# Store of the post-aggregation rows to the output: from a conditional path driven by the largest expert count to one plain store per block, with its semaphores and helper tiles

A Trainium2 kernel in raw Bass, reviewed for correctness before it was run.

## The reference

~~~python
import numpy as np
import jax
import jax.numpy as jnp
def _softmax(x, axis=-1):
    return jax.nn.softmax(x, axis=axis)
def _gelu(x):
    return jax.nn.gelu(x, approximate=True)
def _silu(x):
    return jax.nn.silu(x)
def _sigmoid(x):
    return jax.nn.sigmoid(x)
def _layernorm(x, axis=-1, eps=1e-05):
    m = jnp.mean(x, axis=axis, keepdims=True)
    v = jnp.var(x, axis=axis, keepdims=True)
    return (x - m) / jnp.sqrt(v + eps)
def _scatter_add(tgt, idx, src, axis=0):
    return tgt.at[idx].add(src)
def _segment_sum(src, seg, n):
    return jax.ops.segment_sum(src, seg, n)
kernel_name = 'mk_adj_ffn_d1_adj_r2_e00a68'
def setup_inputs(seed: int=0):
    np.random.seed(seed)
    _w = jnp.asarray
    def _rec_inputs():
        import jax
        import jax.numpy as jnp
        _gk = jax.random.key(seed)
        x = -8.776e-05 + 1 * jax.random.normal(jax.random.fold_in(_gk, 1), (10000, 128), jnp.float32)
        _w = (1.0 + jnp.arange(10000, dtype=jnp.float32)) ** (-0.5)
        _w = _w / _w.mean()
        _pij = jnp.clip(0.0008 * _w[:, None] * _w[None, :], 0.0, 1.0)
        _a = jax.random.uniform(jax.random.fold_in(_gk, 2), (10000, 10000)) < _pij
        _a = jnp.logical_or(_a, jnp.eye(10000, dtype=bool))
        _af = _a.astype(jnp.float32)
        _af = _af * jax.random.uniform(jax.random.fold_in(_gk, 3), (10000, 10000), jnp.float32, 0.05, 1)
        adj = _af
        return (x, adj)
    x, adj = _rec_inputs()
    def _L0_gnn_setup():
        import jax, jax.numpy as jnp
        import numpy as np
        N_USER = 10000
        N_ITEM = 10000
        HID = 128
        key = jax.random.key(seed)
        k1, k2, k3, k4, k5, k6, k7 = jax.random.split(key, 7)
        scale = 1.0 / np.sqrt(HID)
        return {'user_feat': jax.random.normal(k1, (N_USER, HID), dtype=jnp.float32), 'item_feat': jax.random.normal(k2, (N_ITEM, HID), dtype=jnp.float32), 'adj': jax.random.uniform(k3, (N_USER, N_ITEM), dtype=jnp.float32), 'W_item': jax.random.uniform(k4, (HID, HID), dtype=jnp.float32, minval=-scale, maxval=scale), 'b_item': jax.random.uniform(k5, (HID,), dtype=jnp.float32, minval=-scale, maxval=scale), 'W_user': jax.random.uniform(k6, (HID, HID), dtype=jnp.float32, minval=-scale, maxval=scale), 'b_user': jax.random.uniform(k7, (HID,), dtype=jnp.float32, minval=-scale, maxval=scale)}
    _L0_gnn_all = _L0_gnn_setup()
    _L0_gnn_in = {k: v for k, v in _L0_gnn_all.items() if k in ('item_feat', 'W_item', 'b_item', 'W_user', 'b_user')}
    del _L0_gnn_all
    def _L0_ffn_setup():
        import math
        import jax, jax.numpy as jnp
        import numpy as np
        CAPACITY_FACTOR = 1.25
        key = jax.random.key(seed)
        ks = jax.random.split(key, 5)
        B, L, D, F, E = (8, 4096, 128, 512, 8)
        h = jax.random.normal(ks[0], (B, L, D), dtype=jnp.float32)
        gate_w = jax.random.normal(ks[1], (D, E), dtype=jnp.float32) * 0.02
        gate_b = jnp.zeros((E,), dtype=jnp.float32)
        w1 = jax.random.normal(ks[2], (E, D, F), dtype=jnp.float32) * (1.0 / math.sqrt(D))
        b1 = jnp.zeros((E, F), dtype=jnp.float32)
        w2 = jax.random.normal(ks[3], (E, F, D), dtype=jnp.float32) * (1.0 / math.sqrt(F))
        b2 = jnp.zeros((E, D), dtype=jnp.float32)
        return {'h': h, 'gate_w': gate_w, 'gate_b': gate_b, 'w1': w1, 'b1': b1, 'w2': w2, 'b2': b2}
    _L0_ffn_all = _L0_ffn_setup()
    _L0_ffn_in = {k: v for k, v in _L0_ffn_all.items() if k in ('gate_w', 'gate_b', 'w1', 'b1', 'w2', 'b2')}
    del _L0_ffn_all
    return {'x': x, 'adj': adj, 'L0_gnn_item_feat': _L0_gnn_in['item_feat'], 'L0_gnn_W_item': _L0_gnn_in['W_item'], 'L0_gnn_b_item': _L0_gnn_in['b_item'], 'L0_gnn_W_user': _L0_gnn_in['W_user'], 'L0_gnn_b_user': _L0_gnn_in['b_user'], 'L0_ffn_gate_w': _L0_ffn_in['gate_w'], 'L0_ffn_gate_b': _L0_ffn_in['gate_b'], 'L0_ffn_w1': _L0_ffn_in['w1'], 'L0_ffn_b1': _L0_ffn_in['b1'], 'L0_ffn_w2': _L0_ffn_in['w2'], 'L0_ffn_b2': _L0_ffn_in['b2']}
def reference(x, adj, L0_gnn_item_feat, L0_gnn_W_item, L0_gnn_b_item, L0_gnn_W_user, L0_gnn_b_user, L0_ffn_gate_w, L0_ffn_gate_b, L0_ffn_w1, L0_ffn_b1, L0_ffn_w2, L0_ffn_b2):
    import jax
    import jax.numpy as jnp
    def _L0_gnn_ref(user_feat, item_feat, adj, W_item, b_item, W_user, b_user):
        import jax, jax.numpy as jnp
        import numpy as np
        N_USER = 10000
        N_ITEM = 10000
        HID = 128
        h = item_feat @ W_item.T + b_item
        b = user_feat @ W_user.T + b_user
        return jax.nn.relu(adj @ h + b)
    def _L0_ffn_ref(h, gate_w, gate_b, w1, b1, w2, b2):
        import math
        import jax, jax.numpy as jnp
        import numpy as np
        CAPACITY_FACTOR = 1.25
        B, L, D = h.shape
        E = gate_w.shape[1]
        T = B * L
        C = max(1, math.ceil(CAPACITY_FACTOR * T / E))
        x = h.reshape(T, D)
        logits = x @ gate_w + gate_b
        probs = jax.nn.softmax(logits, axis=-1)
        idx = jnp.argmax(probs, axis=-1)
        prb = jnp.take_along_axis(probs, idx[:, None], axis=1)[:, 0]
        one_hot = jax.nn.one_hot(idx, E, dtype=jnp.float32)
        pos = (jnp.cumsum(one_hot, axis=0) * one_hot).sum(-1).astype(jnp.int32) - 1
        kept = pos < C
        pos_safe = jnp.where(kept, pos, C)
        buf = jnp.zeros((E, C, D), dtype=h.dtype).at[idx, pos_safe].set(x, mode='drop')
        hmid = jax.nn.relu(jnp.einsum('ecd,edf->ecf', buf, w1) + b1[:, None, :])
        ybuf = jnp.einsum('ecf,efd->ecd', hmid, w2) + b2[:, None, :]
        pos_g = jnp.minimum(pos, C - 1)
        y_tok = ybuf[idx, pos_g] * (prb * kept)[:, None]
        y = y_tok.reshape(B, L, D)
        y = jnp.nan_to_num(y, nan=0.0, posinf=10000.0, neginf=-10000.0)
        return y
    x = x + _L0_gnn_ref(_layernorm(x, axis=-1), L0_gnn_item_feat, adj, L0_gnn_W_item, L0_gnn_b_item, L0_gnn_W_user, L0_gnn_b_user)
    x = x + _L0_ffn_ref(_layernorm(x, axis=-1)[None], L0_ffn_gate_w, L0_ffn_gate_b, L0_ffn_w1, L0_ffn_b1, L0_ffn_w2, L0_ffn_b2)[0]
    return x
_drawn_inputs = setup_inputs
def setup_inputs(seed=0):
    import zlib
    import numpy as np
    out = dict(_drawn_inputs(seed))
    spreads = {'L0_ffn_gate_b': (0.0, 0.1), 'L0_ffn_b1': (0.0, 0.8), 'L0_ffn_b2': (0.0, 0.701)}
    factors = {}
    for name, (base, spread) in spreads.items():
        noise = np.random.default_rng([zlib.crc32(name.encode()), seed]).standard_normal(out[name].shape)
        drawn = base * np.exp(spread * noise) if base else spread * noise
        out[name] = jnp.asarray(drawn.astype(out[name].dtype))
    for name, factor in factors.items():
        out[name] = (out[name] * factor).astype(out[name].dtype)
    return out
~~~

## The kernel before

This version passed the check below.

Parts that the change does not touch are left out, as marked.

~~~python
import concourse.bass as bass
from concourse import mybir
from contextlib import ExitStack
P = 128
T = 10000
N = 10000
D = 128
E = 8
F = 512
FC = F // P
C = 1563
EPS = 1e-5
U = 500
NB = T // U
TP = 125
TJ = U // TP
KT = N // P
REST = N - KT * P
CT = 2
FULL = KT // CT
CHUNKS = FULL + 1
PER_ROW = 26
RAW = 10
SPLIT = 5
AHEAD = 2
ROWS = 112
BLOCKS = 14
CP = ROWS * BLOCKS
GROUPS = [4, 4, 3, 3]
GFIRST = [0, 4, 8, 11]
G = len(GROUPS)
LEAD = 2
DOWN_LAG = 2
W = 132
MEAN, RSTD, PROB, TOKEN = 128, 129, 130, 131
NOWHERE = 1 << 20
IDENT, TRI, ONES, REV, EOFF, TOK0, CONST_W = 0, 128, 256, 384, 416, 448, 452
WIT, WUT, BITEM, ITREST, GATEW, GATEB, BUSER, B1, B2, WEIGHT_W = 0, 128, 256, 384, 400, 408, 440, 441, 473, 481
def build(nc, adj_main, adj_rest, x, item_t, const, weights, w1, w2, out):
    f32, f32r, i32 = mybir.dt.float32, mybir.dt.float32r, mybir.dt.int32
    ALU, ACT, AX = mybir.AluOpType, mybir.ActivationFunctionType, mybir.AxisListType.X
    slots = nc.dram_tensor("slots", (E * CP, W), f32, kind="Internal").ap()
    x_v = x.rearrange("(u p j) d -> u p j d", p=TP, j=TJ)
    out_v = out.rearrange("(u p j) d -> u p j d", p=TP, j=TJ)
    slots_v = slots.rearrange("(e p b) w -> e p b w", e=E, p=ROWS)
    slots_b = slots.rearrange("(e p b) w -> e b p w", e=E, p=ROWS)
    y_all = nc.dram_tensor("y_all", (E, P, CP), f32, kind="Internal").ap()
    def wait_alone(engine, semaphore, value):
        if type(value) is not int:
            engine.compute_val(value)
        engine.wait_ge(consts_in, 32)
        engine.wait_ge(semaphore, value)
    def stream(ctx, cst, wgt):
        def sb(name, shape, dt=f32):
            return ctx.enter_context(nc.sbuf_tensor(name, shape, dt))
        def pb(name, shape):
            return ctx.enter_context(nc.psum_tensor(name, shape, f32))
        def sem(name):
            return ctx.enter_context(nc.semaphore(name))
        h_hi = sb("h_hi", [P, (KT + 1) * D], f32r)
        h_lo = sb("h_lo", [P, (KT + 1) * D], f32r)
        raw = [sb(f"raw{i}", [P, CT * U]) for i in range(RAW)]
        raw_rest = sb("raw_rest", [P, U])
        a_hi = [sb(f"a_hi{i}", [P, CT * U], f32r) for i in range(SPLIT)]
        a_lo = [sb(f"a_lo{i}", [P, CT * U], f32r) for i in range(SPLIT)]
        itm = [sb(f"itm{i}", [P, CT * P]) for i in range(4)]
        fill = sb("fill", [ROWS, W])
        xin = [sb(f"xin{i}", [TP, TJ, D]) for i in range(2)]
        pay = sb("pay", [TP, TJ, W])
        pay_i = pay[:].bitcast(i32)
        st1 = sb("st1", [TP, TJ, 6])
        st2 = sb("st2", [TP, TJ, 6])
        mv1 = sb("mv1", [TP, TJ, 2])
        mv2 = sb("mv2", [TP, TJ, 2])
        std1 = sb("std1", [TP, TJ])
        std2 = sb("std2", [TP, TJ])
        rstd1 = sb("rstd1", [TP, TJ])
        xn1 = sb("xn1", [TP, TJ, D])
        xn2 = sb("xn2", [TP, TJ, D])
        xn1t = sb("xn1t", [P, U])
        xn2t = sb("xn2t", [P, U])
        rt = sb("rt", [P, U])
        eps = sb("eps", [P, 1])
        logit = sb("logit", [TP, TJ, E])
        lmax = sb("lmax", [TP, TJ])
        ex = sb("ex", [TP, TJ, E])
        esum = sb("esum", [TP, TJ])
        rsum = sb("rsum", [TP, TJ])
        prob = sb("prob", [TP, TJ, E])
        cand = sb("cand", [TP, TJ, E])
        cmax = sb("cmax", [TP, TJ])
        onehot = sb("onehot", [TP, TJ, E])
        rowsum = sb("rowsum", [TP, E])
        carry = sb("carry", [TP, E])
        before = sb("before", [TP, TJ, E])
        over = sb("over", [TP, TJ, E])
        where = sb("where", [TP, TJ, E])
        slot = sb("slot", [TP, TJ])
        slot_i = sb("slot_i", [TP, TJ], i32)
        tok = sb("tok", [TP, TJ])
        most = sb("most", [TP, 1])
        most_i = sb("most_i", [TP, 1], i32)
        acc = [pb(f"acc{i}", [P, U]) for i in range(2)]
        ps_r = pb("ps_r", [TP, TJ, D])
        ps_x1 = pb("ps_x1", [P, U])
        ps_x2 = pb("ps_x2", [P, U])
        ps_l = pb("ps_l", [TP, 64])
        ps_h = [pb(f"ps_h{i}", [P, CT * D]) for i in range(2)]
        zeroed, filled, fill_set = sem("zeroed"), sem("filled"), sem("fill_set")
        raw_full = [sem(f"raw_full{i}") for i in range(RAW)]
        rest_full = sem("rest_full")
        itm_full = [sem(f"itm_full{i}") for i in range(4)]
        x_full = [sem(f"x_full{i}") for i in range(2)]
        hi_ready, lo_ready, chunk_done, user_added = sem("hi_ready"), sem("lo_ready"), sem("chunk_done"), sem("user_added")
        h_made, hhi_ready, hlo_ready = sem("h_made"), sem("hhi_ready"), sem("hlo_ready")
        st1_ready, mv1_ready, std1_ready, rstd1_ready = sem("st1_ready"), sem("mv1_ready"), sem("std1_ready"), sem("rstd1_ready")
        xn1_ready, xn1_turned, xn1t_ready = sem("xn1_ready"), sem("xn1_turned"), sem("xn1t_ready")
        relu_ready, relu_turned, x1_ready, x1_stored = sem("relu_ready"), sem("relu_turned"), sem("x1_ready"), sem("x1_stored")
        st2_ready, mv2_ready, std2_ready, rstd2_ready = sem("st2_ready"), sem("mv2_ready"), sem("std2_ready"), sem("rstd2_ready")
        xn2_ready, xn2_turned, xn2t_ready, logits_made = sem("xn2_ready"), sem("xn2_turned"), sem("xn2t_ready"), sem("logits_made")
        route = sem("route")
        shifted_ready, exp_ready, rowsum_ready, counts_made = sem("shifted_ready"), sem("exp_ready"), sem("rowsum_ready"), sem("counts_made")
        slots_ready, scattered = sem("slots_ready"), sem("scattered")
        most_ready, x1_done = sem("most_ready"), sem("x1_done")
        placed, summed, set_up = sem("placed"), sem("summed"), sem("set_up")
        ROUTE_STEPS = 16
        ident = cst[:, IDENT:IDENT + P]
        def blocks(e, body):
            body(0, 0)
            body(1, 1)
            with e.Fori(1, NB // 2) as i:
                body(i * 2, 0)
                body(i * 2 + 1, 1)
        def tiles(c):
            return CT if c < FULL else 1
        def source(c):
            return raw[c % RAW][:] if c < FULL else raw_rest[:]
        block = ctx.enter_context(nc.Block())
        @block.sync
        def _(sp):
            sp.dma_start(cst[:], const).then_inc(consts_in, 16)
            sp.dma_start(wgt[:], weights).then_inc(consts_in, 16)
            def load_item(c):
                if c >= 4:
                    sp.wait_ge(h_made, c - 3)
                sp.dma_start(itm[c % 4][:], item_t[:, c * CT * P:(c + 1) * CT * P]).then_inc(itm_full[c % 4], 16)
            def body(u, par):
                first = type(u) is int and u == 0
                if not (type(u) is int and u < 2):
                    sp.wait_ge(x1_ready, u - 1)
                sp.dma_start(xin[par][:], x_v[u]).then_inc(x_full[par], 16)
                for c in range(FULL):
                    if first:
                        load_item(c)
                    if not (first and c < RAW):
                        sp.wait_ge(lo_ready, u * CHUNKS + (c - RAW + 1))
                    row, at = c * CT // PER_ROW, c * CT % PER_ROW
                    sp.dma_start(raw[c % RAW][:], adj_main[u, row, :, at * U:(at + CT) * U]).then_inc(raw_full[c % RAW], 16)
                    if c == 10:
                        if first:
                            sp.wait_ge(zeroed, 1)
                        else:
                            sp.wait_ge(lo_ready, u * CHUNKS)
                        sp.dma_start(raw_rest[0:REST, :], adj_rest[u, :, :]).then_inc(rest_full, 16)
                    if c == 6 and not (type(u) is int and u < 2):
                        store_x1(u - 2)
                    if first and c % 4 == 3 and c // 4 < E:
                        if c == 3:
                            sp.wait_ge(fill_set, 2)
                        sp.dma_start(slots_v[c // 4], fill[:].unsqueeze(1).to_broadcast([ROWS, BLOCKS, W])).then_inc(filled, 16)
            def store_x1(v):
                wait_alone(sp, most_ready, v + 1)
                sp.wait_ge(consts_in, 32)
                most = sp.value_load(most_i[0:1, 0:1])
                with sp.If(most > C):
                    sp.dma_start(out_v[v], pay[:, :, 0:D]).then_inc(x1_stored, 16)
                    sp.wait_ge(x1_stored, 16)
                    sp.sem_clear(x1_stored)
                sp.sem_inc(x1_done, 1)
            blocks(sp, body)
            sp.dma_start(w1r_0[:], w1[0]).then_inc(w_first, 16)
            sp.dma_start(w2r_0[:], w2[0].rearrange("(f p) d -> p f d", p=P)).then_inc(w_first, 16)
            store_x1(NB - 2)
            store_x1(NB - 1)
            sp.wait_ge(w_first, 32)
        @block.scalar
        def _(act):
            def h_high(c):
                act.wait_ge(h_made, c + 1)
                rows, n, at = (P, CT * D, c * CT * D) if c < FULL else (REST, D, KT * D)
                nc.scalar.activation(h_hi[0:rows, at:at + n], ps_h[c % 2][0:rows, 0:n], ACT.Copy).then_inc(hhi_ready, 1)
            def split_high(u, c):
                if c < FULL:
                    loads = (FULL - c % RAW - 1) // RAW + 1
                    act.wait_ge(raw_full[c % RAW], (u * loads + (c // RAW + 1)) * 16)
                else:
                    act.wait_ge(rest_full, (u + 1) * 16)
                if not (type(u) is int and u == 0 and c < SPLIT):
                    act.wait_ge(chunk_done, u * CHUNKS + (c - SPLIT + 1))
                nc.scalar.activation(a_hi[c % SPLIT][:, 0:tiles(c) * U], source(c), ACT.Copy).then_inc(hi_ready, 1)
            def relu(v, par):
                act.wait_ge(chunk_done, (v + 1) * CHUNKS)
                if not (type(v) is int and v == 0):
                    act.wait_ge(relu_turned, v)
                nc.scalar.activation(rt[:], acc[par][:], ACT.Relu, bias=wgt[:, BUSER:BUSER + 1]).then_inc(relu_ready, 1)
            def std_1(u):
                act.wait_ge(mv1_ready, u + 1)
                nc.scalar.activation(std1[:], mv1[:, :, 1], ACT.Sqrt, bias=eps[0:TP, :]).then_inc(std1_ready, 1)
            def std_2(v):
                act.wait_ge(mv2_ready, v + 1)
                nc.scalar.activation(std2[:], mv2[:, :, 1], ACT.Sqrt, bias=eps[0:TP, :]).then_inc(std2_ready, 1)
            def copy_xn1t(u):
                act.wait_ge(xn1_turned, u + 1)
                if not (type(u) is int and u == 0):
                    act.wait_ge(user_added, u)
                nc.scalar.activation(xn1t[:], ps_x1[:], ACT.Copy).then_inc(xn1t_ready, 1)
            def copy_xn2t(v):
                act.wait_ge(xn2_turned, v + 1)
                if not (type(v) is int and v == 0):
                    act.wait_ge(logits_made, v)
                nc.scalar.activation(xn2t[:], ps_x2[:], ACT.Copy).then_inc(xn2t_ready, 1)
            def exp_(v):
                act.wait_ge(shifted_ready, v + 1)
                nc.scalar.activation(ex[:], logit[:], ACT.Exp).then_inc(exp_ready, 1)
            def body(u, par):
                first = type(u) is int and u == 0
                for c in range(CHUNKS):
                    split_high(u, c)
                    if first and c + 1 < CHUNKS:
                        h_high(c + 1)
                    if c == 3 and not first:
                        relu(u - 1, 1 - par)
                    if c == 13:
                        std_1(u)
                        if not first:
                            std_2(u - 1)
                    if c == 21:
                        copy_xn1t(u)
                    if c == 23 and not first:
                        copy_xn2t(u - 1)
                    if c == 28 and not first:
                        exp_(u - 1)
            act.wait_ge(consts_in, 32)
            act.wait_ge(set_up, 1)
            h_high(0)
            blocks(act, body)
            relu(NB - 1, 1)
            std_2(NB - 1)
            copy_xn2t(NB - 1)
            exp_(NB - 1)
        @block.vector
        def _(dve):
            nc.vector.memset(raw_rest[:], 0.0).then_inc(zeroed, 1)
            nc.vector.memset(eps[:], EPS)
            nc.vector.memset(carry[:], 0.0)
            nc.vector.memset(h_hi[:, KT * D:].bitcast(f32), 0.0)
            nc.vector.memset(h_lo[:, KT * D:].bitcast(f32), 0.0).then_inc(set_up, 1)
            nc.vector.memset(fill[:], 0.0).then_inc(fill_set, 1)
            dve.wait_ge(fill_set, 1)
            nc.vector.memset(fill[:, TOKEN:TOKEN + 1].bitcast(i32), NOWHERE).then_inc(fill_set, 1)
            dve.wait_ge(consts_in, 32)
            nc.vector.tensor_copy(tok[:], cst[0:TP, TOK0:TOK0 + TJ])
            dve.wait_ge(set_up, 1)
            def h_low(c):
                dve.wait_ge(hhi_ready, c + 1)
                rows, n, at = (P, CT * D, c * CT * D) if c < FULL else (REST, D, KT * D)
                nc.vector.tensor_tensor(h_lo[0:rows, at:at + n], ps_h[c % 2][0:rows, 0:n],
                                        h_hi[0:rows, at:at + n].bitcast(f32), ALU.subtract).then_inc(hlo_ready, 1)
            def split_low(u, c):
                dve.wait_ge(hi_ready, u * CHUNKS + (c + 1))
                n = tiles(c) * U
                nc.vector.tensor_tensor(a_lo[c % SPLIT][:, 0:n], source(c), a_hi[c % SPLIT][:, 0:n].bitcast(f32),
                                        ALU.subtract).then_inc(lo_ready, 1)
            def stats_1(u, par):
                dve.wait_ge(x_full[par], (u + (2 - par)) * 8)
                for j in range(TJ):
                    last = nc.vector.bn_stats(st1[:, j, :], xin[par][:, j, :])
                last.then_inc(st1_ready, 1)
                wait_alone(dve, st1_ready, u + 1)
                for j in range(TJ):
                    last = nc.vector.bn_aggr(mv1[:, j, :], st1[:, j, :])
                last.then_inc(mv1_ready, 1)
            def norm_1(u, par):
                dve.wait_ge(std1_ready, u + 1)
                nc.vector.reciprocal(rstd1[:], std1[:]).then_inc(rstd1_ready, 1)
                dve.wait_ge(rstd1_ready, u + 1)
                if not (type(u) is int and u == 0):
                    dve.wait_ge(xn1_turned, u)
                for j in range(TJ):
                    last = nc.vector.tensor_scalar(xn1[:, j, :], xin[par][:, j, :], mv1[:, j, 0:1], rstd1[:, j:j + 1],
                                                   ALU.subtract, ALU.mult)
                last.then_inc(xn1_ready, 1)
            def add_x1(v, par):
                dve.wait_ge(relu_turned, v + 1)
                if not (type(v) is int and v == 0):
                    dve.wait_ge(scattered, v * (16 * TJ))
                    dve.wait_ge(x1_done, v)
                nc.vector.tensor_tensor(pay[:, :, 0:D], ps_r[:], xin[par][:], ALU.add).then_inc(x1_ready, 1)
            def stats_2(v):
                dve.wait_ge(x1_ready, v + 1)
                for j in range(TJ):
                    last = nc.vector.bn_stats(st2[:, j, :], pay[:, j, 0:D])
                last.then_inc(st2_ready, 1)
                wait_alone(dve, st2_ready, v + 1)
                for j in range(TJ):
                    last = nc.vector.bn_aggr(mv2[:, j, :], st2[:, j, :])
                last.then_inc(mv2_ready, 1)
            def norm_2(v):
                dve.wait_ge(std2_ready, v + 1)
                nc.vector.tensor_copy(pay[:, :, MEAN], mv2[:, :, 0])
                nc.vector.reciprocal(pay[:, :, RSTD], std2[:]).then_inc(rstd2_ready, 1)
                dve.wait_ge(rstd2_ready, v + 1)
                if not (type(v) is int and v == 0):
                    dve.wait_ge(xn2_turned, v)
                for j in range(TJ):
                    last = nc.vector.tensor_scalar(xn2[:, j, :], pay[:, j, 0:D], mv2[:, j, 0:1], pay[:, j, RSTD:RSTD + 1],
                                                   ALU.subtract, ALU.mult)
                last.then_inc(xn2_ready, 1)
            def wide(a):
                return a.unsqueeze(2).to_broadcast([TP, TJ, E])
            steps = [0]
            def step(v, instruction):
                steps[0] += 1
                instruction.then_inc(route, 1)
                dve.wait_ge(route, v * ROUTE_STEPS + steps[0])
            def gate_shift(v):
                steps[0] = 0
                dve.wait_ge(logits_made, v + 1)
                gateb = wgt[0:TP, GATEB:GATEB + TJ * E].rearrange("p (j e) -> p j e", e=E)
                step(v, nc.vector.tensor_tensor(logit[:], ps_l[:, 0:TJ * E].rearrange("p (j e) -> p j e", e=E), gateb, ALU.add))
                step(v, nc.vector.reduce_max(lmax[:], logit[:], AX))
                nc.vector.tensor_tensor(logit[:], logit[:], wide(lmax[:]), ALU.subtract).then_inc(shifted_ready, 1)
            def softmax(v):
                dve.wait_ge(exp_ready, v + 1)
                step(v, nc.vector.reduce_sum(esum[:], ex[:], AX))
                step(v, nc.vector.reciprocal(rsum[:], esum[:]))
                step(v, nc.vector.tensor_tensor(prob[:], ex[:], wide(rsum[:]), ALU.mult))
                step(v, nc.vector.reduce_max(pay[:, :, PROB], prob[:], AX))
            def choose(v):
                step(v, nc.vector.tensor_tensor(cand[:], prob[:], wide(pay[:, :, PROB]), ALU.is_equal))
                step(v, nc.vector.tensor_tensor(cand[:], cand[:], cst[0:TP, REV:REV + TJ * E].rearrange("p (j e) -> p j e", e=E), ALU.mult))
                step(v, nc.vector.reduce_max(cmax[:], cand[:], AX))
            def count_rows(v):
                step(v, nc.vector.tensor_tensor(onehot[:], cand[:], wide(cmax[:]), ALU.is_equal))
                nc.vector.reduce_sum(rowsum[:], onehot[:].rearrange("p j e -> p e j"), AX).then_inc(rowsum_ready, 1)
            def place(v):
                dve.wait_ge(counts_made, v + 1)
                step(v, nc.vector.tensor_tensor(before[:, 0, :], ps_l[:, 32:32 + E], carry[:], ALU.add))
                for j in range(1, TJ):
                    step(v, nc.vector.tensor_tensor(before[:, j, :], before[:, j - 1, :], onehot[:, j - 1, :], ALU.add))
            def address(v):
                nc.vector.tensor_tensor(carry[:], carry[:], ps_l[:, 40:40 + E], ALU.add)
                nc.vector.tensor_scalar(over[:], before[:], float(C), float(NOWHERE), ALU.is_ge, ALU.mult)
                step(v, nc.vector.tensor_tensor(where[:], before[:], cst[0:TP, EOFF:EOFF + TJ * E].rearrange("p (j e) -> p j e", e=E), ALU.add))
                step(v, nc.vector.tensor_tensor(where[:], where[:], over[:], ALU.add))
            def slots_of(v):
                nc.vector.tensor_copy(pay_i[:, :, TOKEN], tok[:])
                nc.vector.tensor_scalar(tok[:], tok[:], float(U), None, ALU.add)
                nc.vector.tensor_tensor(where[:], where[:], onehot[:], ALU.mult).then_inc(placed, 1)
                dve.wait_ge(placed, v + 1)
                nc.vector.reduce_sum(slot[:], where[:], AX)
                nc.vector.reduce_max(most[:], carry[:], AX).then_inc(summed, 1)
                dve.wait_ge(summed, v + 1)
                nc.vector.tensor_copy(slot_i[:], slot[:]).then_inc(slots_ready, 1)
                nc.vector.tensor_copy(most_i[:], most[:]).then_inc(most_ready, 1)
                assert steps[0] == ROUTE_STEPS, steps[0]
            def body(u, par):
                first = type(u) is int and u == 0
                for c in range(CHUNKS):
                    split_low(u, c)
                    if first and c + 1 < CHUNKS:
                        h_low(c + 1)
                    if c == 2:
                        stats_1(u, par)
                    if c == 15:
                        norm_1(u, par)
                    if not first:
                        if c == 8:
                            add_x1(u - 1, 1 - par)
                        if c == 10:
                            stats_2(u - 1)
                        if c == 17:
                            norm_2(u - 1)
                        if c == 26:
                            gate_shift(u - 1)
                        if c == 29:
                            softmax(u - 1)
                        if c == 30:
                            choose(u - 1)
                        if c == 31:
                            count_rows(u - 1)
                        if c == 33:
                            place(u - 1)
                        if c == 34:
                            address(u - 1)
                        if c == 35:
                            slots_of(u - 1)
            h_low(0)
            blocks(dve, body)
            add_x1(NB - 1, 1)
            stats_2(NB - 1)
            norm_2(NB - 1)
            gate_shift(NB - 1)
            softmax(NB - 1)
            choose(NB - 1)
            count_rows(NB - 1)
            place(NB - 1)
            address(NB - 1)
            slots_of(NB - 1)
        @block.tensor
        def _(pe):
            def make_h(c):
                if c < FULL:
                    pe.wait_ge(itm_full[c % 4], (c // 4 + 1) * 16)
                if c >= 2:
                    pe.wait_ge(hlo_ready, c - 1)
                for k in range(tiles(c)):
                    rows = P if c < FULL else REST
                    items = itm[c % 4][:, k * P:(k + 1) * P] if c < FULL else wgt[:, ITREST:ITREST + REST]
                    o = ps_h[c % 2][0:rows, k * D:(k + 1) * D]
                    nc.tensor.matmul(o, items, wgt[:, WIT:WIT + D], start=True, stop=False)
                    last = nc.tensor.matmul(o, cst[:, ONES:ONES + rows], wgt[:, BITEM:BITEM + D], start=False, stop=True)
                last.then_inc(h_made, 1)
            def products(u, par, c):
                if type(u) is int and u == 0:
                    pe.wait_ge(hlo_ready, c + 1)
                pe.wait_ge(lo_ready, u * CHUNKS + (c + 1))
                if c == 0 and not (type(u) is int and u < 2):
                    pe.wait_ge(relu_ready, u - 1)
                for k in range(tiles(c)):
                    t = c * CT + k
                    hi, lo = a_hi[c % SPLIT][:, k * U:(k + 1) * U], a_lo[c % SPLIT][:, k * U:(k + 1) * U]
                    wh, wl = h_hi[:, t * D:(t + 1) * D], h_lo[:, t * D:(t + 1) * D]
                    nc.tensor.matmul(acc[par][:], wh, hi, start=(t == 0), stop=False)
                    nc.tensor.matmul(acc[par][:], wh, lo, start=False, stop=False)
                    last = nc.tensor.matmul(acc[par][:], wl, hi, start=False, stop=(t == KT))
                last.then_inc(chunk_done, 1)
            def user_part(u, par):
                pe.wait_ge(xn1t_ready, u + 1)
                nc.tensor.matmul(acc[par][:], wgt[:, WUT:WUT + D], xn1t[:], start=False, stop=False).then_inc(user_added, 1)
            def turn_xn1(u):
                pe.wait_ge(xn1_ready, u + 1)
                for j in range(TJ):
                    last = nc.tensor.transpose(ps_x1[:, j * TP:(j + 1) * TP], xn1[:, j, :], ident[0:TP, 0:TP])
                last.then_inc(xn1_turned, 1)
            def turn_relu(v):
                pe.wait_ge(relu_ready, v + 1)
# ... lines 448 to 465 left out
            def body(u, par):
                first = type(u) is int and u == 0
                for c in range(CHUNKS):
                    if first and c + AHEAD < CHUNKS:
                        make_h(c + AHEAD)
                    products(u, par, c)
                    if c == 17:
                        turn_xn1(u)
                    if c == 25:
                        user_part(u, par)
                    if not first:
                        if c == 5:
                            turn_relu(u - 1)
# ... lines 479 to 482 left out
                        if c == 32:
                            count(u - 1)
            pe.wait_ge(consts_in, 32)
            make_h(0)
            make_h(1)
            blocks(pe, body)
            turn_relu(NB - 1)
            turn_xn2(NB - 1)
            logits(NB - 1)
            count(NB - 1)
        @block.gpsimd
        def _(pool):
            def scatter(v):
                wait_alone(pool, slots_ready, v + 1)
                for j in range(TJ):
                    nc.gpsimd.indirect_dma_start(slots, bass.IndirectOffsetOnAxis(ap=slot_i[:, j:j + 1], axis=0),
                                                 pay[:, j, :], None, bounds_check=E * CP - 1,
                                                 oob_is_err=False).then_inc(scattered, 16)
            pool.wait_ge(filled, 16 * E)
            with pool.Fori(0, NB) as v:
                scatter(v)
            pool.wait_ge(scattered, 16 * TJ * NB)
    def experts(ctx, cst, wgt):
        def sb(name, shape, dt=f32):
            return ctx.enter_context(nc.sbuf_tensor(name, shape, dt))
        def pb(name, shape):
            return ctx.enter_context(nc.psum_tensor(name, shape, f32))
        def sem(name):
            return ctx.enter_context(nc.semaphore(name))
        GC = max(GROUPS) * ROWS
# ... lines 513 to 536 left out
        ps_o = [pb(f"ps_o{i}", [ROWS, 4, D]) for i in range(2)]
        w_full = [sem(f"w_full{i}") for i in range(2)]
        natx_full = [sem(f"natx_full{i}") for i in range(2)]
        natx_first = sem("natx_first")
        natr_full = [sem(f"natr_full{i}") for i in range(2)]
        whi_ready, wlo_ready, xs_ready, x_turned = sem("whi_ready"), sem("wlo_ready"), sem("xs_ready"), sem("x_turned")
        xh_ready, xl_ready, up_made, relu_done = sem("xh_ready"), sem("xl_ready"), sem("up_made"), sem("relu_done")
        hh_ready, hl_ready, down_made, yt_ready = sem("hh_ready"), sem("hl_ready"), sem("down_made"), sem("yt_ready")
        y_turned, res_ready, shift_ready = sem("y_turned"), sem("res_ready"), sem("shift_ready")
        y_stored = [sem(f"y_stored{i}") for i in range(2)]
        flagging, bad_counted = sem("flagging"), sem("bad_counted")
        written = [sem(f"written{i}") for i in range(G)]
        ident = cst[:, IDENT:IDENT + P]
        def each(e, body):
            body(0, 0)
            with e.Fori(0, (E - 2) // 2) as i:
                body(i * 2 + 1, 1)
                body(i * 2 + 2, 0)
# ... lines 555 to 674 left out
        def _(dve):
# ... lines 676 to 738 left out
            dve.wait_ge(flagging, 2)
            nc.vector.reduce_sum(ybads[:], ybad[:], AX).then_inc(flagging, 1)
            dve.wait_ge(bad_counted, 1)
            nc.vector.tensor_copy(not_finite[:], ps_x[0:1, 0:1]).then_inc(flagging, 1)
# ... lines 743 to 801 left out
        def _(pool):
            def write(e, q, g):
                wait_alone(pool, res_ready, e * G + (g + 1))
                for k in range(GROUPS[g]):
                    token = natr[q][:].bitcast(i32)[:, GFIRST[g] + k, TOKEN:TOKEN + 1]
                    nc.gpsimd.indirect_dma_start(out, bass.IndirectOffsetOnAxis(ap=token, axis=0), res[g][:, k, :], None,
                                                 bounds_check=T - 1, oob_is_err=False).then_inc(written[g], 16)
# ... lines 809 to 816 left out
    def guard(ctx, cst):
        def sb(name, shape, dt=f32):
            return ctx.enter_context(nc.sbuf_tensor(name, shape, dt))
# ... lines 820 to 824 left out
        less = sb("less", [ROWS, D])
        finite = sb("finite", [ROWS, D], i32)
        fixed = sb("fixed", [ROWS, D])
        ps = ctx.enter_context(nc.psum_tensor("ps", [ROWS, D], f32))
        loaded, turned, guarding, rewritten, block_free = [
            ctx.enter_context(nc.semaphore(n)) for n in ("loaded", "turned", "guarding", "rewritten", "block_free")]
        STEPS = 5
        def every(engine, body):
            flag = engine.value_load(not_finite[0:1, 0:1])
            with engine.If(flag > 0):
                with engine.Fori(0, E) as e:
                    with engine.Fori(0, BLOCKS) as b:
                        body(e, b, e * BLOCKS + (b + 1))
        block = ctx.enter_context(nc.Block())
# ... lines 839 to 868 left out
        def _(pool):
            pool.sem_inc(block_free, 1)
            def body(e, b, k):
                wait_alone(pool, guarding, k * STEPS)
                nc.gpsimd.indirect_dma_start(out, bass.IndirectOffsetOnAxis(ap=row[:].bitcast(i32)[:, TOKEN:TOKEN + 1], axis=0),
                                             fixed[:], None, bounds_check=T - 1, oob_is_err=False).then_inc(rewritten, 16)
                wait_alone(pool, rewritten, k * 16)
                pool.sem_inc(block_free, 1)
            every(pool, body)
    with ExitStack() as ctx:
        not_finite = ctx.enter_context(nc.sbuf_tensor("not_finite", [1, 1], i32))
        consts_in = ctx.enter_context(nc.semaphore("consts_in"))
        w1r_0 = ctx.enter_context(nc.sbuf_tensor("w1r0", [P, F], f32))
        w2r_0 = ctx.enter_context(nc.sbuf_tensor("w2r0", [P, FC, D], f32))
        w_first = ctx.enter_context(nc.semaphore("w_first"))
        cst = ctx.enter_context(nc.sbuf_tensor("cst", [P, CONST_W], f32))
        wgt = ctx.enter_context(nc.sbuf_tensor("wgt", [P, WEIGHT_W], f32))
        with ExitStack() as inner:
            stream(inner, cst, wgt)
        with ExitStack() as inner:
            experts(inner, cst, wgt)
        with ExitStack() as inner:
            guard(inner, cst)
def kernel(x, adj, L0_gnn_item_feat, L0_gnn_W_item, L0_gnn_b_item, L0_gnn_W_user, L0_gnn_b_user,
# ... lines 893 to 896 left out
    f = np.float32
    a = np.asarray(adj).reshape(NB, TP, TJ, N)
    main = np.empty((NB, KT // PER_ROW, P, PER_ROW, TJ, TP), f)
    for u in range(NB):
        t = np.ascontiguousarray(a[u].transpose(2, 1, 0))
        main[u] = t[:KT * P].reshape(KT // PER_ROW, PER_ROW, P, TJ, TP).transpose(0, 2, 1, 3, 4)
    rest = np.ascontiguousarray(a[:, :, :, KT * P:].transpose(0, 3, 2, 1)).reshape(NB, REST, U)
    item_t = np.ascontiguousarray(np.asarray(L0_gnn_item_feat).T)
    const = np.zeros((P, CONST_W), f)
# ... lines 906 to 908 left out
    const[:, REV:REV + TJ * E] = np.tile(np.arange(E, 0, -1), TJ)
    const[:, EOFF:EOFF + TJ * E] = np.tile(np.arange(E) * CP, TJ)
# ... lines 911 to 917 left out
    weights[:, GATEB:GATEB + TJ * E] = np.tile(np.asarray(L0_ffn_gate_b), TJ)
# ... lines 919 to 921 left out
    arrays = {
        "adj_main": main.reshape(NB, KT // PER_ROW, P, PER_ROW * U), "adj_rest": rest, "x_in": np.ascontiguousarray(x),
        "item_t": item_t, "const": const, "weights": weights,
        "w1_in": np.ascontiguousarray(L0_ffn_w1), "w2_in": np.ascontiguousarray(L0_ffn_w2),
    }
    nc = bacc.Bacc("TRN2", target_bir_lowering=False, num_devices=1)
    args = [nc.dram_tensor(k, v.shape, mybir.dt.from_np(v.dtype), kind="ExternalInput").ap() for k, v in arrays.items()]
    out = nc.dram_tensor("out", (T, D), mybir.dt.float32, kind="ExternalOutput").ap()
# ... lines 930 to 932 left out
~~~

## The change

Tokens that overflow their expert's capacity must leave the kernel as the aggregation result, and the expert phase overwrites every other row. The earlier version stored a block's rows only when the largest running expert count exceeded `C`, which cost two Vector instructions, a register load and a branch per block. This version stores each block's `pay[:, :, 0:D]` unconditionally from the Sync queue as soon as `add_x1` has written it. The cumulative count of `x1_stored` replaces the `x1_done` handshake before the tile is used again.

~~~diff
--- before.py
+++ after.py
@@ -97,10 +97,8 @@
         where = sb("where", [TP, TJ, E])
         slot = sb("slot", [TP, TJ])
         slot_i = sb("slot_i", [TP, TJ], i32)
         tok = sb("tok", [TP, TJ])
-        most = sb("most", [TP, 1])
-        most_i = sb("most_i", [TP, 1], i32)
         acc = [pb(f"acc{i}", [P, U]) for i in range(2)]
         ps_r = pb("ps_r", [TP, TJ, D])
         ps_x1 = pb("ps_x1", [P, U])
         ps_x2 = pb("ps_x2", [P, U])
@@ -120,9 +118,8 @@
         xn2_ready, xn2_turned, xn2t_ready, logits_made = sem("xn2_ready"), sem("xn2_turned"), sem("xn2t_ready"), sem("logits_made")
         route = sem("route")
         shifted_ready, exp_ready, rowsum_ready, counts_made = sem("shifted_ready"), sem("exp_ready"), sem("rowsum_ready"), sem("counts_made")
         slots_ready, scattered = sem("slots_ready"), sem("scattered")
-        most_ready, x1_done = sem("most_ready"), sem("x1_done")
         placed, summed, set_up = sem("placed"), sem("summed"), sem("set_up")
         ROUTE_STEPS = 16
         ident = cst[:, IDENT:IDENT + P]
         def blocks(e, body):
@@ -161,28 +158,21 @@
                             sp.wait_ge(zeroed, 1)
                         else:
                             sp.wait_ge(lo_ready, u * CHUNKS)
                         sp.dma_start(raw_rest[0:REST, :], adj_rest[u, :, :]).then_inc(rest_full, 16)
-                    if c == 6 and not (type(u) is int and u < 2):
-                        store_x1(u - 2)
+                    if c == 18 and not first:
+                        sp.wait_ge(x1_ready, u)
+                        sp.dma_start(out_v[u - 1], pay[:, :, 0:D]).then_inc(x1_stored, 16)
                     if first and c % 4 == 3 and c // 4 < E:
                         if c == 3:
                             sp.wait_ge(fill_set, 2)
                         sp.dma_start(slots_v[c // 4], fill[:].unsqueeze(1).to_broadcast([ROWS, BLOCKS, W])).then_inc(filled, 16)
-            def store_x1(v):
-                wait_alone(sp, most_ready, v + 1)
-                sp.wait_ge(consts_in, 32)
-                most = sp.value_load(most_i[0:1, 0:1])
-                with sp.If(most > C):
-                    sp.dma_start(out_v[v], pay[:, :, 0:D]).then_inc(x1_stored, 16)
-                    sp.wait_ge(x1_stored, 16)
-                    sp.sem_clear(x1_stored)
-                sp.sem_inc(x1_done, 1)
             blocks(sp, body)
             sp.dma_start(w1r_0[:], w1[0]).then_inc(w_first, 16)
             sp.dma_start(w2r_0[:], w2[0].rearrange("(f p) d -> p f d", p=P)).then_inc(w_first, 16)
-            store_x1(NB - 2)
-            store_x1(NB - 1)
+            sp.wait_ge(x1_ready, NB)
+            sp.dma_start(out_v[NB - 1], pay[:, :, 0:D]).then_inc(x1_stored, 16)
+            sp.wait_ge(x1_stored, 16 * NB)
             sp.wait_ge(w_first, 32)
         @block.scalar
         def _(act):
             def h_high(c):
@@ -293,9 +283,9 @@
             def add_x1(v, par):
                 dve.wait_ge(relu_turned, v + 1)
                 if not (type(v) is int and v == 0):
                     dve.wait_ge(scattered, v * (16 * TJ))
-                    dve.wait_ge(x1_done, v)
+                    dve.wait_ge(x1_stored, v * 16)
                 nc.vector.tensor_tensor(pay[:, :, 0:D], ps_r[:], xin[par][:], ALU.add).then_inc(x1_ready, 1)
             def stats_2(v):
                 dve.wait_ge(x1_ready, v + 1)
                 for j in range(TJ):
@@ -357,13 +347,11 @@
                 nc.vector.tensor_copy(pay_i[:, :, TOKEN], tok[:])
                 nc.vector.tensor_scalar(tok[:], tok[:], float(U), None, ALU.add)
                 nc.vector.tensor_tensor(where[:], where[:], onehot[:], ALU.mult).then_inc(placed, 1)
                 dve.wait_ge(placed, v + 1)
-                nc.vector.reduce_sum(slot[:], where[:], AX)
-                nc.vector.reduce_max(most[:], carry[:], AX).then_inc(summed, 1)
+                nc.vector.reduce_sum(slot[:], where[:], AX).then_inc(summed, 1)
                 dve.wait_ge(summed, v + 1)
                 nc.vector.tensor_copy(slot_i[:], slot[:]).then_inc(slots_ready, 1)
-                nc.vector.tensor_copy(most_i[:], most[:]).then_inc(most_ready, 1)
                 assert steps[0] == ROUTE_STEPS, steps[0]
             def body(u, par):
                 first = type(u) is int and u == 0
                 for c in range(CHUNKS):
~~~

## The check

The check is the build for the chip, then a run in the instruction-level simulator with its race detector on. The run must end, and the outputs must be finite and agree with the reference within bounds. The ways it can end:

A. it passes
B. a data race: two accesses to the same memory (SBUF, PSUM or DRAM) that nothing orders, a PSUM bank conflict among them
C. a semaphore race: a wait that different increments can meet, or an increment or clear that is not ordered with a wait and can change what the wait sees
D. deadlock or hang: instructions wait on each other for ever, whether the build finds the cycle, the simulator stops, or the run times out
E. NaN or inf turns up in an output or on the way
F. wrong values: finite, but they differ from the reference by more than the check allows
G. a read of memory that was never written or still holds another tile's data, or an access out of bounds
H. the build refuses the kernel: no space, an operand or instruction that the hardware rules do not allow, or a check of the builder such as low-precision accumulation
I. the chip stops the program with an error

## The review, before the run

**Reuse of `pay` (highest risk).** `add_x1(v)` writes `pay[:, :, 0:D]`, and Sync's store reads it.
- Write before read: `sp.wait_ge(x1_ready, u)` precedes `out_v[u - 1]`. `x1_ready` reaches u exactly when `add_x1(u-1)` completes.
- Read before next write: `dve.wait_ge(x1_stored, v * 16)` precedes block v's write. By then stores 0 to v-1 make 16v.
- The scatter's read is still covered by `scattered, v * (16 * TJ)`.

**Least trusted place.** The store now starts near c == 18, while Vector is still filling columns of the same tile. `norm_2` writes MEAN and RSTD at c == 17, and PROB and TOKEN follow at c == 29 to 35. Nothing orders the writes of `norm_2` with the DMA.
- The store reads columns 0..127 of each 132-wide row, and the writes hit columns 128..131. No byte is shared.
- No later instruction writes 0:D before the next `add_x1`. `stats_2`, `norm_2` and the scatter only read it.
- Only a detector that compares whole spans instead of bytes would object.

**Store counts.** NB = 20.
- `body(0,0)` stores nothing and `body(1,1)` stores block 0.
- The loop has u = 2..19 and stores blocks 1..18. The tail stores block 19.
- Twenty stores give 320, which matches `sp.wait_ge(x1_stored, 16 * NB)`. The old `sem_clear` is gone, so cumulative counting is right.

**Shared-semaphore ambiguity.** The DMA page of the Trainium skill warns that two in-flight DMAs on one semaphore can satisfy a wait early. Here store v is issued only after `x1_ready` reaches v+1. That follows `add_x1(v)`, which waited for 16v. Only one store is ever in flight, so each threshold has a single source.

**Deadlock.**
- Sync stops at c == 18 of body u, having already issued chunks 0..17 and the rest tile. Vector's `add_x1(u-1)` sits after chunk 8.
- Its relu and transpose sit at c == 3 and c == 5, so they need no later load.
- Its `x1_stored` wait needs store u-2, issued in body u-1. Its `scattered` wait needs `slots_of(u-2)`, also in body u-1.
- In the tail, `add_x1(19)` needs 304, reached by the store in body 19. Sync then waits for `x1_ready` = 20. There is no cycle.

**Output in DRAM.** Stores go to disjoint blocks. The expert scatter rewrites kept rows in a later Block, after Sync has waited for all 320. Dropped rows keep x1, as in the reference, where `prb * kept` is zero. Empty slots carry `NOWHERE` and are discarded by the bounds check.

**Removed ordering.** `most_ready` and `x1_done` guarded `most_i` and `pay`.
- `most_i` no longer exists, and `pay` is covered above.
- `xin` reuse is held by `x1_ready >= u-1`, raw tiles by `lo_ready`, and `itm` by `h_made`.
- `slot_i` reuse is held by `scattered`.
- `ps_l` reuse goes through the unchanged chain from `norm_2` to `logits`.

**Vector chain in `slots_of`.** `summed` moves onto `reduce_sum(slot)`, the producer that `slot_i` needs. Its count is still one per block against `v + 1`. `carry` loses a reader, and its write is still followed by `route` waits before `place(v+1)`. `ROUTE_STEPS` stays 16, since no `step` was added or removed.

**End of the phase.** The last Vector instruction increments `slots_ready`, which Pool waits on. Pool then waits for every scatter.

**Build.** The new wait and DMA have the form of the existing `x1_ready` wait and `x_v[u]` load. `out_v[u - 1]` has indices 1..18 in the loop, all in range. Two tiles and two semaphores disappear. No remaining visible line names `most`, `most_i`, `most_ready` or `x1_done` in `stream`, and the omitted stream lines belong to Tensor.

**Numerics.** The stored bytes are the same `pay` columns as before, and the routing arithmetic is unchanged.

Chances: A 89%, B 4%, C 2%, D 2%, E 0.5%, F 1%, G 0.5%, H 0.5%, I 0.5%.

Forecast: A

## The result

The version passed the check.

## Why

The run passed, so the build accepted the code and the race detector raised nothing. The rest is read from the code. With NB = 20, U = 500 and TJ = 4, KT is 78, FULL is 39 and CHUNKS is 40.

**Reuse of `pay`.** `sp.wait_ge(x1_ready, u)` stands before the store of block u-1, and `x1_ready` reaches u only when `add_x1(u-1)` has completed. In the other direction, `dve.wait_ge(x1_stored, v * 16)` holds the overwrite for block v until stores 0 to v-1 have landed.

**Neighbouring columns.** Vector writes MEAN, RSTD, PROB and TOKEN, columns 128 to 131, with nothing ordering the MEAN and RSTD writes against the store. The store reads `pay[:, :, 0:D]`, columns 0 to 127, so no byte is shared. A DMA at this place that read all W columns would have had nothing to order it with the writes of `norm_2` (not run).

**Counts.** Body 0 stores nothing, body 1 stores block 0, bodies 2 to 19 store blocks 1 to 18, and the tail stores block 19. Twenty stores of 16 make 320, which is `16 * NB`. Removing `sp.sem_clear(x1_stored)` belongs to this. Had the old wait for 16 and the clear stayed, the count would never pass 16 and would fall to 0 before the next store: the wait for 16 in `add_x1(1)` could not be met (not run).

**One store in flight.** Store v follows `x1_ready` at v + 1, which follows `add_x1(v)`, which has waited for 16v. No later store can therefore supply part of an earlier threshold.

**Place of the store on Sync.** Vector runs `add_x1(u-1)` after `split_low(u, 8)`, so it needs chunk 8 of body u. Sync issues the load of chunk c before the `if c == 18` test, so chunks 0 to 18 are already issued when it waits. The chunk 18 load has itself waited for `lo_ready` at u * 40 + 9, the value `split_low(u, 8)` produces. The old store stood at c == 6, where it served block u-2. The new wait for block u-1 at that place would have stopped Sync before it issued chunk 8, and Vector would never reach `add_x1(u-1)`: a deadlock (not run). From c == 8 on that cycle is gone. The remaining needs lie earlier: `relu` after chunk 3, `turn_relu` after chunk 5, and the `scattered` and `x1_stored` counts, which come from body u-1 and before.

**Output rows.** Every row now receives x1 first, and the expert phase then overwrites the kept rows. `sp.wait_ge(x1_stored, 16 * NB)` stands just before Sync's last wait in this Block, so the stores have landed before the experts' Block. Without it, no wait on `x1_stored` would count the store of block 19, which no later `add_x1` waits for (not run).

**Vector chain.** `summed` now sits on `reduce_sum(slot[:], ...)`, the instruction whose result `slot_i` needs, and still rises once per block. Deleting the `reduce_max` that carried it without moving the increment would have hung `dve.wait_ge(summed, v + 1)` (not run).

The evidence does not settle whether any expert overflows on these inputs, so it is open whether a stored row ever survives as the final value. It also does not show how long a store overlaps the column writes, or whether the change is faster.

## On a chip

The DMA page of the Trainium skill gives a Sync-issued transfer the largest engine count up to 16 that divides the slowest dimension of both sides. That is 5 if both sides carry the 125 partitions as that dimension; the other 11 increments are then posted at once, so only the full 16 proves the data has landed. The waits on `x1_stored` are all for full multiples of 16 with one store in flight, so that rule is met for this store, but nothing shown measures a chip run or its timing.

## The review in hindsight

The forecast was right. The deciding step was pairing `sp.wait_ge(x1_ready, u)` with `dve.wait_ge(x1_stored, v * 16)`, then counting twenty stores against 320 and showing that only one is ever in flight. The review also picked out the unordered column writes and closed them by byte range.

Two details are loose. "Sync stops at c == 18 of body u, having already issued chunks 0..17" is one short: the `raw` load for chunk 18 comes before the store in the same trip. "The store now starts near c == 18, while Vector is still filling columns" does not say that c == 18 is Sync's trip number, while the column writes are then placed by Vector's. Sync runs up to `RAW` = 10 chunks ahead, and its chunk 18 load waits only for Vector's chunk 8, so the store can start well before Vector's c == 17. Neither touches the conclusion.

The deadlock argument would have been stronger had it named the limit: any store of block u-1 placed before the load of chunk 8 would have closed a cycle, and c == 6 was such a place.

## What to carry to other kernels

When a store moves within an in-order queue that also issues loads, find the last load its producer needs and check that the load is issued before the store's wait. When a semaphore that was cleared becomes cumulative, recount every trip, the peeled ones and the tail included, and check that no transfer beyond those a threshold counts can be in flight while that threshold is waited for, unless it is issued only after a wait has shown that the counted ones have landed, since the DMA page of the Trainium skill says a later transfer can fill an earlier count. When an instruction that carries an increment is deleted, confirm that the increment moved to the producer the waiter needs or to a later compute instruction of the same engine.
